# A change to a kernel

A Trainium2 kernel in raw Bass. Each change is traced through the code before it is run; then its result is given, and at the end why.

## The inputs

The reference program's inputs, by name, type and shape:

~~~text
x: float32 [4, 512, 256]
ctx_1024: float32 [4, 64, 256]
L0_attn_q_weight: float32 [256, 16, 16]
L0_attn_v_weight: float32 [256, 16, 16]
L0_attn_out_w: float32 [256, 256]
L0_attn_out_b: float32 [256]
L0_xattn_Wq: float32 [256, 1024]
L0_xattn_bq: float32 [1024]
L0_xattn_Wk: float32 [256, 1024]
L0_xattn_bk: float32 [1024]
L0_xattn_Wv: float32 [256, 1024]
L0_xattn_bv: float32 [1024]
L0_xattn_Wo: float32 [1024, 256]
L0_xattn_bo: float32 [256]
L0_ffn_Ws: float32 [256, 8]
L0_ffn_bs: float32 [8]
L0_ffn_W1: float32 [8, 256, 1024]
L0_ffn_b1: float32 [8, 1024]
L0_ffn_W2: float32 [8, 1024, 256]
L0_ffn_b2: float32 [8, 256]
~~~

## The kernel

This version passes the check below. Parts that the changes do not touch are left out, as marked.

~~~python
def build_program(nc, A, out):
    import concourse.bass as bass
    from concourse import mybir
    from concourse.alu_op_type import AluOpType as ALU
    from contextlib import ExitStack
    import numpy as np
    F32, F32R, BF16 = mybir.dt.float32, mybir.dt.float32r, mybir.dt.bfloat16
    I32, U32 = mybir.dt.int32, mybir.dt.uint32
    ACT = mybir.ActivationFunctionType
    AX = mybir.AxisListType
    P = 128
    T, B, D = A["x"].shape
    ROWS = T * B
    NT = ROWS // P
    NJ = B // P
    MC = D // P
    HS = A["L0_attn_q_weight"].shape[1]
    HD = D // HS
    CB, CK, _ = A["ctx_1024"].shape
# ... lines 20 to 23 left out
    E = A["L0_ffn_Ws"].shape[1]
    CAP = ROWS // E
    F = A["L0_ffn_W1"].shape[2]
    FC = F // P
    NH = CAP // P
# ... lines 29 to 31 left out
    SEARCHES = NBITS // 2
# ... lines 33 to 35 left out
    NV = 5
# ... lines 37 to 46 left out
    class At:
# ... lines 48 to 52 left out
        def within(self, count):
            return not isinstance(self.n, int) or 0 <= self.n < count
        @property
        def slot(self):
# ... lines 57 to 63 left out
    def wait(eng, sem, value):
        if isinstance(value, int) and value <= 0:
            return
        eng.wait_ge(sem, value)
    class Order:
        def __init__(self, eng, sem):
            self.eng, self.sem, self.base, self.k = eng, sem, 0, 0
        def __call__(self, ins):
            self.k += 1
            ins.then_inc(self.sem, 1)
            self.eng.wait_ge(self.sem, self.base + self.k)
# ... lines 75 to 81 left out
    with ctx:
        sem = lambda name: ctx.enter_context(nc.semaphore(name))
        def region(tensors, stack=None):
            got = [(stack or ctx).enter_context(nc.sbuf_tensor(n, s, d)) for n, s, d in tensors]
            return got if len(got) > 1 else got[0]
# ... lines 87 to 97 left out
        blk_ones, blk_tri = region([("blk_ones", [P, P], BF16), ("blk_tri", [P, P], BF16)])
        one_col = region([("one_col", [P, 2], F32)])
        neg_half = region([("neg_half", [P, NT], F32)])
        eps_col, warm = region([("eps_col", [P, 1], F32), ("warm", [P, 1], F32)])
        bias_cols, b1_cols = region([("bias_cols", [P, 3 * NC], F32), ("b1_cols", [P, E * FC], F32)])
        bo_bc, ws_sb, bs_bc = region([("bo_bc", [P, D], F32), ("ws_sb", [P, MC, E], F32), ("bs_bc", [P, E], F32)])
        stats, mv, rstd = region([("stats", [P, NT, 6], F32), ("mv", [P, NT, 2], F32), ("rstd", [P, NT], F32)])
        nmean = region([("nmean", [P, NT], F32)])
        stats3, mv3, rstd3 = region([("stats3", [P, 2, 6], F32), ("mv3", [P, 2, 2], F32), ("rstd3", [P, 2], F32)])
        mx, sums, rsum = region([("mx", [P, 2, HX], F32), ("sums", [P, 2, HX], F32), ("rsum", [P, 2, HX], F32)])
        gates, idx = region([("gates", [P, E, NH], F32), ("idx", [P, E, NH], U32)])
# ... lines 109 to 116 stand in the diff
        nmean3, neg_one = region([("nmean3", [P, 2], F32), ("neg_one", [P, 1], F32)])
        kT = region([("kT", [P, 2, CB * CK], F32)])
        (X,), (onehot, iota_rep, xg) = overlay(
            [("X", [P, NT, D], F32)],
            [("onehot", [P, 2, P, NT], BF16), ("iota_rep", [P, P, NT], BF16), ("xg", [P, 2, NH, D], F32)])
        (V_T,), (h_hi, h_lo) = overlay(
            [("V_T", [P, NC, CB, CK], F32)],
            [("h_hi", [P, FC, CAP], F32R), ("h_lo", [P, FC, CAP], F32R)])
# ... lines 125 to 143 left out
        (WqT, mixT, _, ctxT, Wv, Wo), late, ffn = overlay(
            [("WqT", [P, NC, D], F32), ("mixT", [P, MC, T, P], F32), ("room", [P, 2 * D], F32),
             ("ctxT", [P, MC, CB * CK], F32), ("Wv", [P, MC, HK], F32),
             ("Wo", [P, NC, D], F32)],
            [("prob", [P, 2, HX, CK], F32), ("xn2", [P, 2, D], F32), ("xT_hi", [P, 2, MC, P], F32R),
             ("xT_lo", [P, 2, MC, P], F32R), ("xn3", [P, 2, D], F32),
             ("PT_hi", [P, 2, NC, P], F32R), ("PT_lo", [P, 2, NC, P], F32R)],
# ... lines 151 to 164 stand in the diff
        banks += [q_banks[:, 2 * m:2 * m + 2].rearrange("p a n -> p (a n)") for m in range(2)]
        banks += [bank(i) for i in range(4, 8)]
        ex = banks[7][:, 0:(NP + 1) * HS].rearrange("p (a h) -> p a h", h=HS)
        den = banks[7][:, 128:128 + T * HS].rearrange("p (a h) -> p a h", h=HS)
        rden = banks[7][:, 256:256 + T * HS].rearrange("p (a h) -> p a h", h=HS)
        ld_x = [sem(f"ld_x{j}") for j in range(NJ)]
        ld = {n: sem(f"ld_{n}") for n in ("cols", "ctx", "wqa", "attw", "outb", "small", "wq", "wk", "wv")}
        xn3_stored = sem("xn3_stored")
        x2_stored = sem("x2_stored")
        ident_ready, mask_ready, consts_ready, ones_ready = (
            sem(n) for n in ("ident_ready", "mask_ready", "consts_ready", "ones_ready"))
        pool_order, dve_order = sem("pool_order"), sem("dve_order")
        full = [sem(f"full{b}") for b in range(8)]
        cols_ready, ctxT_ready, owT_ready, MT_ready, Nw_ready = (
            sem(n) for n in ("cols_ready", "ctxT_ready", "owT_ready", "MT_ready", "Nw_ready"))
        WqT_ready, bq_placed, kv_ready = (
            sem(n) for n in ("WqT_ready", "bq_placed", "kv_ready"))
        G_hi_ready, G_ready = (sem(n) for n in ("G_hi_ready", "G_ready"))
        V_ready = sem("V_ready")
        H_hi_ready, H_ready = sem("H_hi_ready"), sem("H_ready")
        var1_ready, rstd1_ready, xn1_ready, xnT_ready, q_ready = (
            sem(n) for n in ("var1_ready", "rstd1_ready", "xn1_ready", "xnT_ready", "q_ready"))
        dif_ready, sq_ready, dist_ready, ex_ready, weighted, summed, scaled, mixed, mixT_ready = (
            sem(n) for n in ("dif_ready", "sq_ready", "dist_ready", "ex_ready", "weighted", "summed", "scaled",
                             "mixed", "mixT_ready"))
        xb_ready, x1_ready, var2_ready, rstd2_ready = (
            sem(n) for n in ("xb_ready", "x1_ready", "var2_ready", "rstd2_ready"))
# ... lines 192 to 201 left out
        def block_turns(what, j):
            bank, by = {"T": (0, xnT_ready), "M": (0, mixT_ready), "q": (2, dif_ready), "y": (0, x1_ready)}[what]
# ... lines 204 to 244 left out
        v3 = lambda ap, a: ap.rearrange("p (a n) -> p a n", a=a)
        raw = lambda ap: ap.bitcast(F32)
# ... lines 247 to 253 left out
        def sp_part1(sp):
            def load_x(j):
                sp.dma_start(X[:, j::NJ, :], x_rows[:, j::NJ, :]).then_inc(ld_x[j], 16)
            load_x(0)
            sp.dma_start(wqa[:], wq_s).then_inc(ld["wqa"], 16)
            sp.dma_start(ctx_sb[:], ctx_rows).then_inc(ld["ctx"], 16)
            sp.dma_start(owa[:], ow_s).then_inc(ld["attw"], 16)
            sp.dma_start(wva[:], wv_s).then_inc(ld["attw"], 16)
            load_x(1)
            load_x(2)
            sp.dma_start(Wq[:], chunked(A["L0_xattn_Wq"])).then_inc(ld["wq"], 16)
            load_x(3)
            sp.dma_start(Wk[:], chunked(A["L0_xattn_Wk"])).then_inc(ld["wk"], 16)
            sp.dma_start(Wv[:], chunked(A["L0_xattn_Wv"])).then_inc(ld["wv"], 16)
            sp.dma_start(Wo[:], chunked(A["L0_xattn_Wo"])).then_inc(xn3_stored, 16)
# ... lines 269 to 284 left out
        def pool_more_tables(pool, order):
# ... lines 286 to 296 left out
            for r in range(SEARCHES):
                ins = g.memset(trials_f[:, r, 1:2], float(4 ** (SEARCHES - 1 - r)))
# ... lines 299 to 308 left out
            g.tensor_scalar(blk_half[:], blk_ones[:], 0.5, None, ALU.mult).then_inc(consts_ready, 1)
        def pool_part1(pool, order):
            g = nc.gpsimd
            def inverse_std(tiles, var_ready, n, done):
# ... lines 313 to 317 left out
                g.tensor_scalar(nmean[:, tiles], nmean[:, tiles], -1.0, None, ALU.mult).then_inc(done, 1)
# ... lines 319 to 325 left out
            for s in range(NJ):
                if s >= 1:
                    pool.wait_ge(scaled, s)
                    g.tensor_tensor(acc[:], acc[:], q[:, (s - 1) % 2], ALU.add).then_inc(mixed, 1)
                pool.wait_ge(xn1_ready, T * (s + 1))
                g.tensor_tensor(X[:, s::NJ, :], X[:, s::NJ, :],
                                outb_bc[:].unsqueeze(1).to_broadcast([P, T, D]), ALU.add).then_inc(xb_ready, 1)
# ... lines 333 to 346 left out
        def act_part1(act):
# ... lines 348 to 356 left out
            def xnT_evac(j):
                for m in range(MC):
                    ps = bank_full(act, f"T{j}{m}")
                    a.activation(xnT[:, m], v3(ps[:], T), ACT.Copy).then_inc(xnT_ready, 1)
            def q_evac(j, *halves):
                if j >= 2:
                    act.wait_ge(mixed, j - 1)
                for m in halves or range(2):
                    ps = bank_full(act, f"q{j}{m}")
                    a.activation(q[:, j % 2, 2 * m:2 * m + 2], v3(ps[:], 2), ACT.Copy).then_inc(q_ready, 1)
# ... lines 367 to 392 left out
            def G_evac(c):
                for h in range(2):
                    ps = bank_full(act, f"G{c}{h}")
                    a.activation(of_head(G_hi, c, h), by_chunk(ps), ACT.Copy, scale=DK ** -0.5).then_inc(G_hi_ready, 1)
# ... lines 397 to 408 left out
            a.activation(ctxT[:], v3(ps[:], MC), ACT.Copy).then_inc(ctxT_ready, 1)
            ps = bank_full(act, "owT")
            a.activation(owT[:], v3(ps[:], MC), ACT.Copy).then_inc(owT_ready, 1)
# ... lines 412 to 415 left out
            a.activation(bias_cols[:], ps[:, 0:3 * NC], ACT.Copy).then_inc(cols_ready, 1)
# ... lines 417 to 449 left out
        def dve_part1(dve, order):
            v = nc.vector
            def statistics(j, var_ready):
                for t in range(T):
                    ins = v.bn_stats(stats[:, t * NJ + j, :], X[:, t * NJ + j, :])
                order(ins)
                for t in range(T):
                    ins = v.bn_aggr(mv[:, t * NJ + j, :], stats[:, t * NJ + j, :])
# ... lines 458 to 465 left out
            def WqT_evac(k):
                ps = v3(bank_full(dve, f"WqT{k}")[:], 2)
                for c in range(2):
                    ins = v.tensor_scalar(WqT[:, 2 * k + c, 0:D - 1], ps[:, c, 0:D - 1], ps[:, c, D - 1:D], None,
# ... lines 470 to 480 left out
            def scale(j):
                dve.wait_ge(summed, j + 1)
                v.tensor_tensor(by_head(acc[:]), by_head(acc[:]),
                                rden.rearrange("p a h -> p (a h)").unsqueeze(2).to_broadcast([P, T * HS, HD]),
                                ALU.mult).then_inc(scaled, 1)
            by_head = lambda ap: ap.rearrange("p a (h d) -> p (a h) d", d=HD)
            def differences(s):
# ... lines 488 to 493 left out
                v.tensor_tensor(w[:, 5:6], q_banks[:, 2:3], Q[:, 1:2], ALU.subtract).then_inc(dif_ready, 1)
            def distances(s):
# ... lines 496 to 498 left out
                v.tensor_reduce(dist[:].rearrange("p a h -> p (a h)"),
                                sq[:].rearrange("p a (h d) -> p (a h) d", d=HD), AX.X, ALU.add).then_inc(dist_ready, 1)
            def weigh(s):
                dve.wait_ge(ex_ready, s + 1)
                for t, first, step in ((0, 0, 1), (1, 4, 1), (2, 1, 2), (3, 2, 1)):
                    ins = v.tensor_reduce(den[:, t], ex[:, first:first + 2 * step + 1:step].rearrange("p a h -> p h a"),
# ... lines 505 to 510 left out
                v.tensor_tensor(by_head(w), by_head(w),
                                ex[:, 0:NP].rearrange("p a h -> p (a h)").unsqueeze(2).to_broadcast([P, NP * HS, HD]),
                                ALU.mult).then_inc(weighted, 1)
            for j in range(NJ):
                dve.wait_ge(ld_x[j], 16)
                statistics(j, var1_ready)
                if j == 1:
                    dve.wait_ge(mask_ready, 1)
                    ps = bank_full(dve, "MT")
                    v.tensor_tensor(MTs[:], v3(ps[:, 0:MC * P], MC), mask16[:].unsqueeze(1).to_broadcast([P, MC, P]),
                                    ALU.mult).then_inc(MT_ready, 1)
# ... lines 522 to 552 left out
            v.tensor_tensor(acc[:], acc[:], q[:, s % 2], ALU.add).then_inc(mixed, 1)
# ... lines 554 to 562 left out
            v.memset(masks[:, 1:2], (1 << LOW_BITS) - 1).then_inc(ones_ready, 1)
# ... lines 564 to 685 left out
        LEAD_T, LEAD, LAG = 3, 2, 1
        steps = lambda a, b: [At(0, k, NJ) for k in range(a, b)]
        DONE = LAG + 1
# ... lines 689 to 698 left out
        def pe_H(pe):
            t = nc.tensor
            def H_chunk(c):
                if c == 0:
                    pe.wait_ge(xn3_stored, 16)
# ... lines 704 to 712 left out
        def act_H(act):
            a = nc.scalar
            def H_chunk(c):
                for m in range(2):
                    ps = bank_full(act, f"H{c}{m}")
                    a.activation(H_hi[:, 2 * m:2 * m + 2, c], v3(ps[:], 2), ACT.Copy).then_inc(H_hi_ready, 1)
            return H_chunk
        def dve_H(dve):
            def H_chunk(c):
                for m in range(2):
                    ps = bank_full(dve, f"H{c}{m}")
                    dve.wait_ge(H_hi_ready, 2 * c + m + 1)
                    nc.vector.tensor_tensor(H_lo[:, 2 * m:2 * m + 2, c], v3(ps[:], 2), raw(H_hi[:, 2 * m:2 * m + 2, c]),
                                            ALU.subtract).then_inc(H_ready, 1)
            return H_chunk
        xn2_ready, T_full, xT_hi_ready, xT_ready = (sem(n) for n in ("xn2_ready", "T_full", "xT_hi_ready", "xT_ready"))
        scores_full, max_ready, shifted, exp_ready, rsum_ready, prob_ready = (
            sem(n) for n in ("scores_full", "max_ready", "shifted", "exp_ready", "rsum_ready", "prob_ready"))
        PT_full, PT_hi_ready, PT_ready = sem("PT_full"), sem("PT_hi_ready"), sem("PT_ready")
# ... lines 732 to 737 stand in the diff
            t.matmul(out_ps, hi, rhs_lo, start=False, stop=False)
            return t.matmul(out_ps, lo, rhs_hi, start=False, stop=last_one)
        def pe_step(pe, k):
            t = nc.tensor
            nxt, new, cur, done = k + LEAD_T, k + LEAD, k, k + (-DONE)
# ... lines 743 to 745 left out
            if cur.within(NT):
                s, n = cur.slot, cur.n
                pe.wait_ge(prob_ready, n + 1)
                wait(pe, PT_ready, 2 * n)
# ... lines 750 to 757 left out
            if nxt.within(NT):
                s, n = nxt.slot, nxt.n
                pe.wait_ge(xn2_ready, n + 1)
                wait(pe, xT_ready, n)
                for m in range(MC):
# ... lines 763 to 769 stand in the diff
                    mm = t.transpose(banks[6][:, D + m * P:D + (m + 1) * P], xn3[:, s, m * P:(m + 1) * P], ident[:])
            mm.then_inc(T_full, 1)
            if new.within(NT):
                s, n, b = new.slot, new.n, new.group
                pe.wait_ge(xT_ready, n + 1)
                wait(pe, shifted, n - 1)
                if n < 2:
                    pe.wait_ge(H_ready, max(H_last[2 * s:2 * s + 2]))
                for g in range(2):
                    cols = slice(g * 512, (g + 1) * 512)
# ... lines 780 to 783 left out
            if cur.within(NT):
                s, n, b = cur.slot, cur.n, cur.group
                wait(pe, x2_ready, n)
# ... lines 787 to 805 left out
        def act_step(act, k, H_chunk):
            a = nc.scalar
            ahead, nxt, new, cur, old, done = k + LEAD_T + 1, k + LEAD_T, k + LEAD, k, k + (-LAG), k + (-DONE)
            if cur.within(NT):
                s, n = cur.slot, cur.n
                for g in range(2):
                    act.wait_ge(PT_full, 2 * n + g + 1)
                    a.activation(PT_hi[:, s, 4 * g:4 * g + 4], v3(banks[4 + g][:], 4), ACT.Copy).then_inc(PT_hi_ready, 1)
            if done.within(NT):
                s, n = done.slot, done.n
                act.wait_ge(T_full, n + DONE + LEAD_T + 1)
                a.activation(xn3T[:, s], v3(banks[6][:, D:2 * D], MC), ACT.Copy).then_inc(xn3T_ready, 1)
            if nxt.within(NT):
                s, n = nxt.slot, nxt.n
                act.wait_ge(T_full, n + 1)
                wait(act, scores_full, n - 1)
                a.activation(xT_hi[:, s], v3(banks[6][:, 0:D], MC), ACT.Copy).then_inc(xT_hi_ready, 1)
            if ahead.within(NT) and ahead.n >= len(H_STEPS):
                s, n = ahead.slot, ahead.n
                act.wait_ge(T_full, n - 1)
                a.activation(xn2[:, s, 0:D - 1], X[:, n, 0:D - 1], ACT.Identity, bias=nmean[:, n:n + 1],
# ... lines 827 to 833 stand in the diff
                a.activation(xn3[:, s], X[:, n, :], ACT.Identity, bias=nmean3[:, s:s + 1],
                             scale=rstd3[:, s:s + 1]).then_inc(xn3_ready, 1)
            if new.within(NT):
                s, n = new.slot, new.n
                if k in H_STEPS and k.n in H_BEFORE_EXP:
                    H_chunk(H_BEFORE_EXP[k.n])
                act.wait_ge(shifted, n + 1)
                a.activation(prob[:, s], prob[:, s], ACT.Exp).then_inc(exp_ready, 1)
        def pool_step(pool, k, order):
            g = nc.gpsimd
            nxt, old, normed = k + LEAD_T, k + (-LAG), k + 1
            if old.within(NT):
# ... lines 846 to 855 stand in the diff
                g.tensor_tensor(prob[:, s], prob[:, s], rsum[:, s].unsqueeze(2).to_broadcast([P, HX, CK]),
                                ALU.mult).then_inc(prob_ready, 1)
            if nxt.within(NT):
                n = nxt.n
                pool.wait_ge(xn2_ready, n + 1)
                g.tensor_tensor(X[:, n, :], X[:, n, :], bo_bc[:], ALU.add).then_inc(x1b_ready, 1)
# ... lines 862 to 864 left out
        W1_loaded, W2_loaded = ([sem(f"{w}_loaded{p}") for p in range(PLACES)] for w in ("W1", "W2"))
        W1_hi_ready, W2_hi_ready, W1_ready, W2_ready, W1_late, W2_late = (
            sem(n) for n in ("W1_hi_ready", "W2_hi_ready", "W1_ready", "W2_ready", "W1_late", "W2_late"))
# ... lines 868 to 879 left out
        def W_high(act, nth):
            e, j, part = half(nth)
            p = e % PLACES
            if j < 2:
                act.wait_ge(scores_full, NJ * (e + 1))
                act.wait_ge(W1_loaded[p], 16)
                nc.scalar.activation(W1_hi[:, part, p], W1_raw[:, part, p], ACT.Copy).then_inc(W1_hi_ready, 1)
            else:
                act.wait_ge(out_full, NJ * (e + 1))
                act.wait_ge(W2_loaded[p], 16)
                nc.scalar.activation(W2_hi[:, p, part], W2_raw[:, p, part], ACT.Copy).then_inc(W2_hi_ready, 1)
        def W_low(pool, nth):
            e, j, part = half(nth)
# ... lines 893 to 897 left out
            nc.gpsimd.tensor_tensor(lo[at], W[at], raw(hi[at]), ALU.subtract).then_inc(ready, 1)
        def dve_step(dve, k, order):
            v = nc.vector
            nxt, new, cur, old, normed = k + LEAD_T, k + LEAD, k, k + (-LAG), k + 1
            if old.within(NT):
# ... lines 903 to 905 left out
                v.tensor_tensor(X[:, n, :], banks[7][:, 0:D], X[:, n, :], ALU.add).then_inc(x2_ready, 1)
                dve.wait_ge(x2_ready, n + 1)
            def PT_low():
                for g in range(2):
                    dve.wait_ge(PT_hi_ready, 2 * cur.n + g + 1)
                    c = slice(4 * g, 4 * g + 4)
                    v.tensor_tensor(PT_lo[:, cur.slot, c], v3(banks[4 + g][:], 4), raw(PT_hi[:, cur.slot, c]),
                                    ALU.subtract).then_inc(PT_ready, 1)
            if not new.within(NT):
# ... lines 915 to 920 stand in the diff
                    dve.wait_ge(exp_ready, normed.n + 1)
                    order(v.tensor_reduce(sums[:, normed.slot], prob[:, normed.slot], AX.X, ALU.add))
                    v.reciprocal(rsum[:, normed.slot], sums[:, normed.slot]).then_inc(rsum_ready, 1)
            else:
                if normed.within(NT):
                    dve.wait_ge(exp_ready, normed.n + 1)
                    last = v.tensor_reduce(sums[:, normed.slot], prob[:, normed.slot], AX.X, ALU.add)
                if old.within(NT):
                    last = v.bn_stats(stats3[:, s], X[:, n, :])
                if old.within(NT) or normed.within(NT):
                    order(last)
                if normed.within(NT):
                    v.reciprocal(rsum[:, normed.slot], sums[:, normed.slot]).then_inc(rsum_ready, 1)
                if old.within(NT):
                    v.bn_aggr(mv3[:, s], stats3[:, s]).then_inc(var3_ready, 1)
                if cur.within(NT):
                    PT_low()
            if nxt.within(NT):
                s, n = nxt.slot, nxt.n
                dve.wait_ge(xT_hi_ready, n + 1)
                v.tensor_tensor(xT_lo[:, s], v3(banks[6][:, 0:D], MC), raw(xT_hi[:, s]), ALU.subtract).then_inc(xT_ready, 1)
            if new.within(NT):
                s, n = new.slot, new.n
                dve.wait_ge(scores_full, n + 1)
                wait(dve, PT_full, 2 * (n - 1))
                for g in range(2):
                    hs = slice(8 * g, 8 * g + 8)
                    ps = v3(sc(s)[g][:], 8)
                    v.tensor_reduce(mx[:, s, hs], ps, AX.X, ALU.max).then_inc(max_ready, 1)
                for g in range(2):
                    hs = slice(8 * g, 8 * g + 8)
                    ps = v3(sc(s)[g][:], 8)
                    dve.wait_ge(max_ready, 2 * n + g + 1)
                    ins = v.tensor_tensor(prob[:, s, hs], ps, mx[:, s, hs].unsqueeze(2).to_broadcast([P, 8, CK]),
                                          ALU.subtract)
# ... lines 956 to 962 stand in the diff
                    sp.wait_ge(x2_ready, n + 1)
                    sp.dma_start(out_rows[:, n - NJ + 1:n + 1, :], X[:, n - NJ + 1:n + 1, :]).then_inc(x2_stored, 16)
                    sp.wait_ge(out_full, n + 1)
                    load_W2(sp, n // NJ)
                if n % NJ == 1:
                    sp.wait_ge(scores_full, NJ * (n // NJ + 1))
                    load_W1(sp, n // NJ)
# ... lines 970 to 973 left out
        def act_part2(act):
            H_of = act_H(act)
            def H_chunk(c):
                for nth, chunks in enumerate(H_BEFORE_ACT):
                    if c == chunks[0]:
                        act.wait_ge(rstd2_ready, nth + 1)
                        wait(act, T_full, nth - 1)
# ... lines 981 to 991 left out
        tried_ready, signs_ready = sem("tried_ready"), sem("signs_ready")
        shifted3, exp3_ready, probs_ready, keysT_full, count_full, count_ready = (
            sem(n) for n in ("shifted3", "exp3_ready", "probs_ready", "keysT_full", "count_full",
                             "count_ready"))
        ranks_ready, offsets_full, pos_ready, posT_full, vals_split = (
            sem(n) for n in ("ranks_ready", "offsets_full", "pos_ready", "posT_full", "vals_split"))
        iota_ready = sem("iota_ready")
        flat3 = lambda ap: ap.rearrange("p a b -> p (a b)")
# ... lines 1000 to 1009 left out
        def dve_part3(dve, order):
            v = nc.vector
            dve.wait_ge(logits_full, DONE)
            order(v.tensor_tensor(logits[:], v3(banks[7][:, D:D + NT * E], NT),
                                  bs_bc[:].unsqueeze(1).to_broadcast([P, NT, E]), ALU.add))
            order(v.tensor_reduce(rowmax[:], logits[:], AX.X, ALU.max))
            v.tensor_tensor(logits[:], logits[:], rowmax[:].unsqueeze(2).to_broadcast([P, NT, E]),
                            ALU.subtract).then_inc(shifted3, 1)
            dve.wait_ge(exp3_ready, 1)
            order(v.tensor_reduce(rowmax[:], logits[:], AX.X, ALU.add))
# ... lines 1020 to 1029 stand in the diff
            dve.wait_ge(tried_ready, 1)
            tried, searched = trials_f[:, 0], high[:]
            for r in range(SEARCHES):
                for b in range(1, 3):
                    ins = v.tensor_scalar(flags_all[:, b - 1], searched, tried[:, b:b + 1], None, ALU.is_ge, ALU.add,
                                          accum_out=cnt[:, b - 1:b])
                ins.then_inc(count_ready, 1)
                new = r + 1 in (HIGH_ROUNDS, SEARCHES)
                if r == 0:
                    v.tensor_tensor(bits[:, 1], patterns, masks[:, 1:2].to_broadcast([P, P]), ALU.bitwise_and)
# ... lines 1040 to 1049 left out
                if not new:
                    v.scalar_tensor_tensor(out=trial[:], in0=steps_f[:, r], scalar=reached[:], in1=known,
                                           op0=ALU.mult, op1=ALU.add).then_inc(tried_ready, 1)
                    dve.wait_ge(tried_ready, r + 2)
                    tried = trial
                else:
                    order(v.scalar_tensor_tensor(out=thr[:], in0=step, scalar=reached[:], in1=tried[:, 0:1],
                                                 op0=ALU.mult, op1=ALU.add))
                if r + 1 == HIGH_ROUNDS:
                    v.scalar_tensor_tensor(out=keys[:], in0=high[:], scalar=thr[:], in1=low[:],
                                           op0=ALU.subtract, op1=ALU.add).then_inc(tried_ready, 1)
                    dve.wait_ge(tried_ready, r + 2)
# ... lines 1062 to 1091 stand in the diff
            v.tensor_scalar(halves[0][:, a:b], second[:, a:b], 0.5, None, ALU.is_lt)
            order(v.tensor_scalar(halves[1][:, a:b], second[:, a:b], 0.5, None, ALU.is_ge))
            for h in range(NH):
                v.tensor_tensor(vals_h[:, a:b, :, h], vals[:, a:b],
                                halves[h][:, a:b].unsqueeze(3).to_broadcast([P, b - a, NT, NV]), ALU.mult)
        def act_part3(act):
            act.wait_ge(shifted3, 1)
            nc.scalar.activation(logits[:], logits[:], ACT.Exp).then_inc(exp3_ready, 1)
# ... lines 1100 to 1111 left out
        def pool_part3(pool, order):
# ... lines 1113 to 1125 left out
            order(g.tensor_tensor(rest[:], rest[:], vals[:, :, :, 3], ALU.subtract))
            g.tensor_copy(vals[:, :, :, 4], rest[:]).then_inc(vals_split, 1)
        def pe_part3(pe):
            t = nc.tensor
            pe.wait_ge(probs_ready, 1)
            t.transpose(banks[0][:, 0:P], flat3(probs[:]), ident[:]).then_inc(keysT_full, 1)
            for r in range(SEARCHES):
                pe.wait_ge(count_ready, r + 1)
                t.matmul(banks[1][:, 0:3], blk_ones[:], cnt[:], start=True, stop=False)
# ... lines 1135 to 1153 stand in the diff
            sp.wait_ge(logits_full, DONE)
            sp.wait_ge(xn3_stored, 16 * NT + 16)
            sp.dma_start(b2_bc[:], row_broadcast(A["L0_ffn_b2"].rearrange("e d -> (e d)"), E * D)
                         .rearrange("p (e d) -> p e d", e=E)).then_inc(b2_loaded, 16)
            for e in range(PLACES, E):
                sp.wait_ge(up_full, (FC // 2) * (e - PLACES + 1))
                load_W1(sp, e)
                sp.wait_ge(down_full, NH * (e - PLACES + 1))
                load_W2(sp, e)
# ... lines 1163 to 1181 stand in the diff
                list_of(x)
            transposes(EXPERTS[0])
            list_of(FIRST_LISTS[-1])
            for k in EXPERTS:
# ... lines 1186 to 1192 stand in the diff
                        bank = banks[f // 2]
                        if f % 2 == 0:
                            wait(pe, h_ready, (FC // 2) * (e - 1) + f // 2 + 1)
# ... lines 1196 to 1201 stand in the diff
                            mm.then_inc(up_full, 1)
                if nxt.within(E):
                    transposes(nxt)
                for h in range(NH):
                    if cur.within(E):
                        e, s = cur.n, cur.slot
                        if h == 0:
                            wait_W2(pe, e)
                        wait(pe, y_ready, NH * (e - 1) + h + 1)
                        for f in range(FC):
                            if h == 0 and f % 2 == 0:
                                pe.wait_ge(h_ready, (FC // 2) * e + f // 2 + 1)
                            hs = slice(h * P, (h + 1) * P)
                            mm = product3(banks[6 + h][:, 0:D], h_hi[:, f, hs], h_lo[:, f, hs], W2_hi[:, p, f], W2_lo[:, p, f],
                                          f == 0, f == FC - 1)
                            if ahead.within(E) and h == NH - 1 and f == FC // 2 - 1:
                                list_of(ahead)
                        mm.then_inc(down_full, 1)
        def act_part4(act):
            a = nc.scalar
            def xgT_high(x):
# ... lines 1223 to 1229 stand in the diff
                if cur.within(E):
                    e = cur.n
                    for g in range(FC // 2):
                        n = (FC // 2) * e + g
                        act.wait_ge(up_full, n + 1)
                        wait(act, h_ready, n - 1)
                        for f in (2 * g, 2 * g + 1):
                            ins = a.activation(hbuf[:, g % 2, f % 2], banks[g][:, (f % 2) * CAP:(f % 2 + 1) * CAP],
                                               ACT.Gelu_apprx_tanh, bias=b1_cols[:, e * FC + f:e * FC + f + 1])
                        ins.then_inc(gelu_ready, 1)
                if nxt.within(E):
                    xgT_high(nxt)
                if cur.within(E) and PLACES <= (k + 3).n < E:
# ... lines 1243 to 1245 left out
                    for m in range(MC):
                        a.activation(W1_hi[:, m, p], W1_raw[:, m, p], ACT.Copy).then_inc(W1_hi_ready, 1)
                    act.wait_ge(W2_loaded[p], 32)
                    for part in (slice(0, FC // 2), slice(FC // 2, FC)):
                        a.activation(W2_hi[:, p, part], W2_raw[:, p, part], ACT.Copy).then_inc(W2_hi_ready, 1)
        def pool_part4(pool, order):
            g = nc.gpsimd
            def gather(x):
                e, s = x.n, x.slot
                pool.wait_ge(idx_ready, e + 1)
                wait(pool, xgT_full, e - 1)
# ... lines 1257 to 1263 stand in the diff
            for k in EXPERTS:
                nxt2, cur = k + 2, k
                if nxt2.within(E):
                    gather(nxt2)
                if cur.within(E):
# ... lines 1269 to 1271 left out
                    for h in range(NH):
                        pool.wait_ge(y_ready, NH * e + h + 1)
                        if h == 0:
                            wait(pool, added, 16 * NH * e)
                        g.indirect_dma_start(out_flat, bass.IndirectOffsetOnAxis(ap=idx[:, e, h:h + 1], axis=0),
                                             ybuf[:, h], None, bounds_check=ROWS - 1, oob_is_err=True,
                                             compute_op=ALU.add).then_inc(added, 16)
            pool.wait_ge(added, 16 * NH * E)
        def dve_part4(dve, order):
            v = nc.vector
            dve.wait_ge(iota_ready, 1)
            def outputs(e):
                dve.wait_ge(b2_loaded, 16)
                wait(dve, added, 16 * NH * e)
                for h in range(NH):
                    ins = v.tensor_scalar(ybuf[:, h], b2_bc[:, e], gates[:, e, h:h + 1], None, ALU.mult)
                ins.then_inc(yb_ready, 1)
                dve.wait_ge(yb_ready, e + 1)
                for h in range(NH):
                    dve.wait_ge(down_full, NH * e + h + 1)
                    v.scalar_tensor_tensor(out=ybuf[:, h], in0=banks[6 + h][:, 0:D], scalar=gates[:, e, h:h + 1],
                                           in1=ybuf[:, h], op0=ALU.mult, op1=ALU.add).then_inc(y_ready, 1)
            LOW_AT = [[(1, 3)], [(2, 3)], [(1, 4), (2, 4)], [(1, 5)], [(2, 5), (1, 6)], [(2, 6), (1, 7)], [(2, 7)], []]
            def W_low_late(layer, e):
                p = e % PLACES
                W, hi, lo, hi_ready, late = ((W1_raw, W1_hi, W1_lo, W1_hi_ready, W1_late) if layer == 1 else
                                             (W2_raw, W2_hi, W2_lo, W2_hi_ready, W2_late))
                dve.wait_ge(hi_ready, 2 * (e + 1))
                at = (slice(None), slice(None), p) if layer == 1 else (slice(None), p)
# ... lines 1301 to 1308 stand in the diff
                order(v.tensor_copy(list_sb[:, s], v3(banks[5][:, 0:NH * NV], NH)))
                v.scalar_tensor_tensor(out=idx[:, e], in0=list_sb[:, s, :, 0], scalar=float(P), in1=list_sb[:, s, :, 1],
                                       op0=ALU.mult, op1=ALU.add).then_inc(idx_ready, 1)
# ... lines 1312 to 1320 stand in the diff
            split_vals_beside_pool(2, E, order)
            onehot_of(FIRST_LISTS[2])
            onehot_of(FIRST_LISTS[3])
            read_list(FIRST_LISTS[2])
            xgT_low(EXPERTS[0])
            read_list(FIRST_LISTS[3])
            for k in EXPERTS:
                ahead, nxt, cur = k + LISTS_AHEAD, k + 1, k
                if cur.within(E):
                    e = cur.n
                    for g_ in range(FC // 2):
                        n = (FC // 2) * e + g_
                        dve.wait_ge(gelu_ready, n + 1)
                        if g_ == 0:
                            wait(dve, down_full, NH * e)
                        fs = slice(2 * g_, 2 * g_ + 2)
                        v.tensor_copy(h_hi[:, fs], hbuf[:, g_ % 2]).then_inc(h_hi_ready, 1)
                        dve.wait_ge(h_hi_ready, n + 1)
                        v.tensor_tensor(h_lo[:, fs], hbuf[:, g_ % 2], raw(h_hi[:, fs]), ALU.subtract).then_inc(h_ready, 1)
# ... lines 1340 to 1399 left out
~~~

## The check

Each version is built for the chip and then run in the instruction-level simulator with its race detector on. The run must end, and the outputs must be finite and agree with the reference within bounds. A version can fail by a data race, a semaphore race, a deadlock, NaN or inf, wrong values, a read of memory that it has not written, or a refusal by the build. The simulator fills memory that was never written with NaN and refuses most reads of bytes that still belong to an earlier tile.

## Change 1, to the kernel above

~~~diff
--- before.py
+++ after.py
@@ -109,8 +109,7 @@
         trials_f, steps_f, turned = region([("trials_f", [P, SEARCHES, 5], F32), ("steps_f", [P, SEARCHES, 5], F32),
                                             ("turned", [P, 5], F32)])
         blk_half, sgn, signs = region([("blk_half", [P, P], BF16), ("sgn", [P, 1], BF16), ("signs", [P, P], BF16)])
-        masks, bits, high, low = region([("masks", [P, 2], I32), ("bits", [P, 2, P], I32), ("high", [P, P], F32),
-                                         ("low", [P, P], F32)])
+        masks, high, low = region([("masks", [P, 2], I32), ("high", [P, P], F32), ("low", [P, P], F32)])
         probs = region([("probs", [P, E, NT], F32)])
         flags_all = region([("flags_all", [P, 3, P], BF16)])
         xn3T = region([("xn3T", [P, 2, MC, P], F32)])
@@ -151,14 +150,13 @@
             [("xgT_hi", [P, 2, MC, CAP], F32R), ("xgT_lo", [P, 2, MC, CAP], F32R), ("hbuf", [P, 2, 2, CAP], F32),
              ("ybuf", [P, 2, D], F32), ("keys", [P, P], F32), ("thr", [P, 1], F32), ("trial", [P, 5], F32),
              ("base", [P, 5], F32), ("reached", [P, 1], F32), ("flags", [P, 3], F32),
-             ("cnt", [P, 3], BF16), ("gt", [P, P], F32),
-             ("eq", [P, P], F32), ("rank_gt", [P, P], F32), ("rank_eq", [P, P], F32), ("ones_f", [P, P], F32),
+             ("cnt", [P, 3], BF16), ("taken", [P, 2, P], F32), ("ranks", [P, 2, P], F32), ("ones_f", [P, 2, P], F32),
              ("offs", [P, 4], F32), ("vals", [P, E, NT, NV], BF16), ("vals_h", [P, E, NT, NH, NV], BF16),
              ("posm", [P, E, NT], BF16), ("second", [P, E, NT], F32), ("list_sb", [P, 2, NH, NV], F32),
              ("rest", [P, E, NT], F32), ("b2_bc", [P, E, D], F32), ("logits", [P, NT, E], F32), ("rowmax", [P, NT], F32)])
         prob, xn2, xT_hi, xT_lo, xn3, PT_hi, PT_lo = late
-        (xgT_hi, xgT_lo, hbuf, ybuf, keys, thr, trial, base, reached, flags, cnt, gt, eq,
-         rank_gt, rank_eq, ones_f, offs, vals, vals_h, posm, second, list_sb, rest, b2_bc, logits, rowmax) = ffn
+        (xgT_hi, xgT_lo, hbuf, ybuf, keys, thr, trial, base, reached, flags, cnt, taken,
+         ranks, ones_f, offs, vals, vals_h, posm, second, list_sb, rest, b2_bc, logits, rowmax) = ffn
         bank = lambda i: ctx.enter_context(nc.psum_tensor(f"bank{i}", [P, 512], F32))
         banks = [bank(0), bank(1)]
         q_banks = ctx.enter_context(nc.psum_tensor("q_banks", [P, T, D], F32))
@@ -732,6 +730,9 @@
         x1b_ready, out_full, x2_ready, var3_ready, rstd3_ready, xn3_ready = (
             sem(n) for n in ("x1b_ready", "out_full", "x2_ready", "var3_ready", "rstd3_ready", "xn3_ready"))
         xn3T_ready, logits_full = sem("xn3T_ready"), sem("logits_full")
+        last_xn3_ready = sem("last_xn3_ready")
+        def xn3_of(n):
+            return (xn3_ready, n + 1) if n < NT - 1 else (last_xn3_ready, 1)
         def product3(out_ps, hi, lo, rhs_hi, rhs_lo, first, last_one):
             t = nc.tensor
             t.matmul(out_ps, hi, rhs_hi, start=first, stop=False)
@@ -763,7 +764,7 @@
                     mm = t.transpose(banks[6][:, m * P:(m + 1) * P], xn2[:, s, m * P:(m + 1) * P], ident[:])
             if done.within(NT):
                 s, n = done.slot, done.n
-                pe.wait_ge(xn3_ready, n + 1)
+                pe.wait_ge(*xn3_of(n))
                 if not nxt.within(NT):
                     pe.wait_ge(xT_ready, NT)
                 for m in range(MC):
@@ -827,7 +828,7 @@
                              scale=rstd[:, n:n + 1]).then_inc(xn2_ready, 1)
             for nth in halves_at(k):
                 W_high(act, nth)
-            if old.within(NT):
+            if old.within(NT - 1):
                 s, n = old.slot, old.n
                 act.wait_ge(rstd3_ready, n + 1)
                 act.wait_ge(xn3_stored, 16 * n + 16)
@@ -846,10 +847,14 @@
                 s, n = old.slot, old.n
                 pool.wait_ge(var3_ready, n + 1)
                 order(g.tensor_tensor(rstd3[:, s:s + 1], mv3[:, s, 1:2], eps_col[:], ALU.add))
-                g.tensor_tensor(nmean3[:, s:s + 1], mv3[:, s, 0:1], neg_one[:], ALU.mult)
-                order(g.tensor_tensor(rstd3[:, s:s + 1], rstd3[:, s:s + 1], neg_half[:, 0:1], ALU.pow))
-                g.tensor_tensor(nmean3[:, s:s + 1], nmean3[:, s:s + 1], rstd3[:, s:s + 1],
-                                ALU.mult).then_inc(rstd3_ready, 1)
+                if n == NT - 1:
+                    g.tensor_tensor(rstd3[:, s:s + 1], rstd3[:, s:s + 1], neg_half[:, 0:1],
+                                    ALU.pow).then_inc(rstd3_ready, 1)
+                else:
+                    g.tensor_tensor(nmean3[:, s:s + 1], mv3[:, s, 0:1], neg_one[:], ALU.mult)
+                    order(g.tensor_tensor(rstd3[:, s:s + 1], rstd3[:, s:s + 1], neg_half[:, 0:1], ALU.pow))
+                    g.tensor_tensor(nmean3[:, s:s + 1], nmean3[:, s:s + 1], rstd3[:, s:s + 1],
+                                    ALU.mult).then_inc(rstd3_ready, 1)
             if normed.within(NT):
                 s, n = normed.slot, normed.n
                 pool.wait_ge(rsum_ready, n + 1)
@@ -915,6 +920,12 @@
                 if old.within(NT):
                     order(v.bn_stats(stats3[:, s], X[:, n, :]))
                     v.bn_aggr(mv3[:, s], stats3[:, s]).then_inc(var3_ready, 1)
+                    if n == NT - 1:
+                        dve.wait_ge(var3_ready, NT)
+                        dve.wait_ge(rstd3_ready, NT)
+                        dve.wait_ge(xn3_stored, 16 * NT)
+                        v.tensor_scalar(xn3[:, s], X[:, n, :], mv3[:, s, 0:1], rstd3[:, s:s + 1], ALU.subtract,
+                                        ALU.mult).then_inc(last_xn3_ready, 1)
                 if cur.within(NT):
                     PT_low()
                 if normed.within(NT):
@@ -956,7 +967,7 @@
                 ins.then_inc(shifted, 1)
         def sp_part2(sp):
             for n in range(NT):
-                sp.wait_ge(xn3_ready, n + 1)
+                sp.wait_ge(*xn3_of(n))
                 sp.wait_ge(xn3_stored, 16 * n + 16)
                 sp.dma_start(xn3_tiles[:, n, :], xn3[:, n % 2]).then_inc(xn3_stored, 16)
                 if n % NJ == NJ - 1:
@@ -1020,10 +1031,12 @@
             order(v.reciprocal(rowmax[:], rowmax[:]))
             v.tensor_tensor(probs[:].rearrange("p e i -> p i e"), logits[:],
                             rowmax[:].unsqueeze(2).to_broadcast([P, NT, E]), ALU.mult).then_inc(probs_ready, 1)
-            v.memset(ones_f[:], 1.0)
+            order(v.memset(ones_f[:], 1.0))
+            v.memset(ones_f[:, 1, 0:1], 0.0)
             dve.wait_ge(keysT_full, 1)
             dve.wait_ge(ones_ready, 1)
             patterns = banks[0][:, 0:P].bitcast(I32)
+            bits = v3(banks[0][:, P:3 * P].bitcast(I32), 2)
             order(v.tensor_tensor(bits[:, 0], patterns, masks[:, 0:1].to_broadcast([P, P]), ALU.bitwise_and))
             v.memset(cnt[:, 2:3], float(P // 2))
             v.tensor_copy(high[:], bits[:, 0]).then_inc(tried_ready, 1)
@@ -1062,30 +1075,28 @@
                     tried, searched = trials_f[:, r + 1], keys[:]
             t_f = thr[:]
             dve.wait_ge(xn3_stored, 16 * NT + 16)
-            v.tensor_scalar(gt[:], keys[:], t_f, None, ALU.is_gt)
-            order(v.tensor_scalar(eq[:], keys[:], t_f, None, ALU.is_equal))
-            v.tensor_tensor_scan(rank_gt[:], ones_f[:], gt[:], 0.0, ALU.mult, ALU.add)
-            order(v.tensor_tensor_scan(rank_eq[:], ones_f[:], eq[:], 0.0, ALU.mult, ALU.add))
-            v.tensor_copy(cnt[:, 0:1], rank_gt[:, P - 1:P])
-            v.tensor_copy(cnt[:, 1:2], rank_eq[:, P - 1:P]).then_inc(ranks_ready, 1)
+            v.tensor_scalar(taken[:, 0], keys[:], t_f, None, ALU.is_gt)
+            order(v.tensor_scalar(taken[:, 1], keys[:], t_f, None, ALU.is_equal))
+            order(v.tensor_tensor_scan(flat3(ranks[:]), flat3(ones_f[:]), flat3(taken[:]), 0.0, ALU.mult, ALU.add))
+            v.tensor_copy(cnt[:, 0:2], ranks[:, :, P - 1]).then_inc(ranks_ready, 1)
             dve.wait_ge(offsets_full, 1)
-            order(v.tensor_copy(offs[:, 0:3], banks[1][:, 8:11]))
-            order(v.tensor_tensor(offs[:, 1:2], offs[:, 1:2], offs[:, 2:3], ALU.add))
-            v.scalar_tensor_tensor(out=rank_gt[:], in0=rank_gt[:], scalar=offs[:, 0:1], in1=gt[:], op0=ALU.add, op1=ALU.mult)
-            order(v.scalar_tensor_tensor(out=rank_eq[:], in0=rank_eq[:], scalar=offs[:, 1:2], in1=eq[:],
-                                         op0=ALU.add, op1=ALU.mult))
-            v.tensor_tensor(keys[:], rank_gt[:], rank_eq[:], ALU.add).then_inc(pos_ready, 1)
+            order(v.tensor_copy(offs[:, 0:2], banks[1][:, 8:10]))
+            for k in range(2):
+                ins = v.scalar_tensor_tensor(out=ranks[:, k], in0=ranks[:, k], scalar=offs[:, k:k + 1], in1=taken[:, k],
+                                             op0=ALU.add, op1=ALU.mult)
+            order(ins)
+            v.tensor_tensor(keys[:], ranks[:, 0], ranks[:, 1], ALU.add).then_inc(pos_ready, 1)
             dve.wait_ge(posT_full, 1)
             posT = v3(banks[0][:, 0:P], E)
             order(v.tensor_scalar(second[:], posT, P + 0.5, None, ALU.is_ge))
             order(v.scalar_tensor_tensor(out=posm[:], in0=second[:], scalar=-float(P), in1=posT, op0=ALU.mult, op1=ALU.add))
             dve.wait_ge(vals_split, 1)
-            split_vals(0, 2, order)
-        def split_vals(a, b, order):
-            v = nc.vector
-            both = second[:, a:b].unsqueeze(3).to_broadcast([P, b - a, NT, NV])
-            order(v.tensor_tensor(vals_h[:, a:b, :, 1], vals[:, a:b], both, ALU.mult))
-            v.tensor_tensor(vals_h[:, a:b, :, 0], vals[:, a:b], vals_h[:, a:b, :, 1], ALU.subtract)
+            split_vals_by_position(0)
+        def split_vals_by_position(e):
+            posT = v3(banks[0][:, 0:P], E)[:, e].unsqueeze(2).to_broadcast([P, NT, NV])
+            for h, op in enumerate((ALU.is_lt, ALU.is_ge)):
+                nc.vector.scalar_tensor_tensor(out=vals_h[:, e, :, h], in0=posT, scalar=P + 0.5, in1=vals[:, e],
+                                               op0=op, op1=ALU.mult)
         def split_vals_beside_pool(a, b, order):
             v = nc.vector
             halves = [v3(banks[1][:, (h + 1) * P:(h + 2) * P], E) for h in range(NH)]
@@ -1135,19 +1146,27 @@
                 pe.wait_ge(signs_ready, r + 1)
                 t.matmul(banks[1][:, 2:3], blk_half[:], sgn[:], start=False, stop=True).then_inc(count_full, 1)
             pe.wait_ge(ranks_ready, 1)
-            t.matmul(banks[1][:, 8:10], blk_tri[:], cnt[:, 0:2], start=True, stop=True)
-            t.matmul(banks[1][:, 10:11], blk_ones[:], cnt[:, 0:1], start=True, stop=True).then_inc(offsets_full, 1)
+            t.matmul(banks[1][:, 8:10], blk_tri[:], cnt[:, 0:2], start=True, stop=False)
+            t.matmul(banks[1][:, 9:10], blk_ones[:], cnt[:, 0:1], start=False, stop=True).then_inc(offsets_full, 1)
             pe.wait_ge(pos_ready, 1)
             t.transpose(banks[0][:, 0:P], keys[:], ident[:]).then_inc(posT_full, 1)
         onehot_ready, list_full, idx_ready, gates_ready = (
             sem(n) for n in ("onehot_ready", "list_full", "idx_ready", "gates_ready"))
-        gathered = [sem("gathered0"), sem("gathered1")]
+        gathered = [[sem(f"gathered{s}{h}") for h in range(NH)] for s in range(2)]
         xgT_full, xgT_hi_ready, xgT_ready = sem("xgT_full"), sem("xgT_hi_ready"), sem("xgT_ready")
         gelu_ready, h_hi_ready, h_ready, y_ready, yb_ready, b2_loaded = (
             sem(n) for n in ("gelu_ready", "h_hi_ready", "h_ready", "y_ready", "yb_ready", "b2_loaded"))
         up_full, down_full = sem("up_full"), sem("down_full")
         added = sem("added")
         EXPERTS = [At(0, e, 2) for e in range(E)]
+        def xgT_parts(e):
+            return MC + e
+        def xgT_bank(e, m):
+            return banks[3][:, 0:CAP] if e == 0 and m > 0 else banks[4][:, m * CAP:(m + 1) * CAP]
+        def chunks_of(e):
+            if e == 0:
+                return [(slice(m, m + 1), xgT_bank(e, m).unsqueeze(1)) for m in range(MC)]
+            return [(slice(0, MC), v3(banks[4][:], MC))]
         LISTS_AHEAD = 4
         FIRST_LISTS = [At(0, e, 2) for e in range(LISTS_AHEAD)]
         def sp_part4(sp):
@@ -1163,19 +1182,22 @@
         def pe_part4(pe):
             t = nc.tensor
             def list_of(x):
-                pe.wait_ge(onehot_ready, x.n + 1)
+                pe.wait_ge(onehot_ready, x.n + 1 if x.n == 0 else x.n + 2)
                 wait(pe, gates_ready, x.n)
                 for i in range(NT):
+                    if x.n == 0 and i == NT // 2:
+                        pe.wait_ge(onehot_ready, 2)
                     mm = t.matmul(banks[5][:, 0:NH * NV], onehot[:, x.slot, :, i],
                                   vals_h[:, x.n, i].rearrange("p h v -> p (h v)"), start=i == 0, stop=i == NT - 1)
                 mm.then_inc(list_full, 1)
             def transposes(x):
                 e, s = x.n, x.slot
-                pe.wait_ge(gathered[s], 32 * (e // 2 + 1))
-                wait(pe, xgT_ready, e)
-                for m in range(MC):
-                    for h in range(NH):
-                        mm = t.transpose(banks[4][:, m * CAP + h * P:m * CAP + (h + 1) * P],
+                if e > 0:
+                    pe.wait_ge(xgT_ready, xgT_parts(e - 1))
+                for h in range(NH):
+                    pe.wait_ge(gathered[s][h], 16 * (e // 2 + 1))
+                    for m in range(MC):
+                        mm = t.transpose(xgT_bank(e, m)[:, h * P:(h + 1) * P],
                                          xg[:, s, h, m * P:(m + 1) * P], ident[:])
                 mm.then_inc(xgT_full, 1)
             for x in FIRST_LISTS[:-1]:
@@ -1186,7 +1208,7 @@
                 ahead, nxt, cur = k + LISTS_AHEAD, k + 1, k
                 if cur.within(E):
                     e, s = cur.n, cur.slot
-                    pe.wait_ge(xgT_ready, e + 1)
+                    pe.wait_ge(xgT_ready, xgT_parts(e) if e > 0 else 1)
                     p = e % PLACES
                     wait_W1(pe, e)
                     for f in range(FC):
@@ -1196,6 +1218,8 @@
                         o = bank[:, (f % 2) * CAP:(f % 2 + 1) * CAP]
                         fs = slice(f * P, (f + 1) * P)
                         for m in range(MC):
+                            if e == 0 and f == 0 and m == MC - 1:
+                                pe.wait_ge(xgT_ready, xgT_parts(0))
                             mm = product3(o, W1_hi[:, m, p, fs], W1_lo[:, m, p, fs], xgT_hi[:, s, m], xgT_lo[:, s, m],
                                           m == 0, m == MC - 1)
                         if f % 2:
@@ -1223,7 +1247,8 @@
                 e, s = x.n, x.slot
                 act.wait_ge(xgT_full, e + 1)
                 wait(act, up_full, (FC // 2) * (e - 1))
-                a.activation(xgT_hi[:, s], v3(banks[4][:], MC), ACT.Copy).then_inc(xgT_hi_ready, 1)
+                for m, bank in chunks_of(e):
+                    a.activation(xgT_hi[:, s, m], bank, ACT.Copy).then_inc(xgT_hi_ready, 1)
             xgT_high(EXPERTS[0])
             for k in EXPERTS:
                 nxt, cur = k + 1, k
@@ -1257,7 +1282,7 @@
                 for h in range(NH):
                     g.indirect_dma_start(xg[:, s, h], None, xn3_dram,
                                          bass.IndirectOffsetOnAxis(ap=idx[:, e, h:h + 1], axis=0),
-                                         bounds_check=ROWS - 1, oob_is_err=False).then_inc(gathered[s], 16)
+                                         bounds_check=ROWS - 1, oob_is_err=False).then_inc(gathered[s][h], 16)
             pool.wait_ge(xn3_stored, 16 * NT + 16)
             gather(EXPERTS[0])
             gather(EXPERTS[1])
@@ -1301,8 +1326,11 @@
                 v.tensor_tensor(lo[at], W[at], raw(hi[at]), ALU.subtract).then_inc(late, 1)
             def onehot_of(x):
                 wait(dve, list_full, x.n - 1)
-                v.tensor_tensor(onehot[:, x.slot], posm[:, x.n].unsqueeze(1).to_broadcast([P, P, NT]), iota_rep[:],
-                                ALU.is_equal).then_inc(onehot_ready, 1)
+                for part in (slice(0, NT // 2), slice(NT // 2, NT)) if x.n == 0 else (slice(0, NT),):
+                    tiles = part.stop - part.start
+                    v.tensor_tensor(onehot[:, x.slot, :, part],
+                                    posm[:, x.n, part].unsqueeze(1).to_broadcast([P, P, tiles]), iota_rep[:, :, part],
+                                    ALU.is_equal).then_inc(onehot_ready, 1)
             def read_list(x):
                 e, s = x.n, x.slot
                 dve.wait_ge(list_full, e + 1)
@@ -1312,9 +1340,12 @@
                 v.tensor_reduce(gates[:, e], list_sb[:, s, :, 2:NV], AX.X, ALU.add).then_inc(gates_ready, 1)
             def xgT_low(x):
                 e, s = x.n, x.slot
-                dve.wait_ge(xgT_hi_ready, e + 1)
-                v.tensor_tensor(xgT_lo[:, s], v3(banks[4][:], MC), raw(xgT_hi[:, s]), ALU.subtract).then_inc(xgT_ready, 1)
+                for m, bank in chunks_of(e):
+                    dve.wait_ge(xgT_hi_ready, m.stop if e == 0 else xgT_parts(e))
+                    v.tensor_tensor(xgT_lo[:, s, m], bank, raw(xgT_hi[:, s, m]),
+                                    ALU.subtract).then_inc(xgT_ready, 1)
             onehot_of(FIRST_LISTS[0])
+            split_vals_by_position(1)
             onehot_of(FIRST_LISTS[1])
             read_list(FIRST_LISTS[0])
             read_list(FIRST_LISTS[1])
~~~

### Trace

1. Hunks in order, without judgement.
 - `bits` leaves SBUF. `gt`, `eq`, `rank_gt`, `rank_eq` and `ones_f [P,P]` become `taken`, `ranks` and `ones_f`, each `[P,2,P]`, in the `ffn` overlay.
 - New semaphore `last_xn3_ready` and helper `xn3_of`, used by PE and SP. ACT stops at tile NT-2, Pool shortens its last tile, and DVE writes the last `xn3`.
 - `bits` becomes a view of `banks[0][:, P:3*P]`.
 - One scan over 256 elements, one two-column copy into `cnt`, two `offs` columns, a loop over `k`, and `split_vals_by_position`.
 - The offset matmuls accumulate in `banks[1]` column 9.
 - `gathered` becomes 2x2 semaphores. Expert 0's `xgT` is spread over banks 4 and 3, with `xgT_parts` counts.
 - `onehot_of` expert 0 is in two halves. `split_vals_by_position(1)` is added in part 4.

2. Sizes. Banks of 512 floats split as 2D give D=256, MC=2. Eight heads per 512 floats give CK=64, HX=16. Part 2 uses two groups of four chunks, NC=8. T=4 (`den` over t=0..3) and the four `load_x` calls (NJ=4) give NT=16. `probs` transposes as E*NT=128, so E=8, CAP=256, NH=2.

3. Does the moved `ffn` layout put an early write on a live `xn3`? Taking the lists in order, `late` has `prob` 0-8192, `xn2` to 10240, `xT_hi` to 12288, `xT_lo` to 14336, `xn3` 14336-16384. Tile 15 is slot 1, 15360-16384. In `ffn`, `xgT_hi`, `xgT_lo`, `hbuf` and `ybuf` end at 14336, `keys` at 14848, and the small columns near 14914. `taken` then covers about 14914-15938, `ranks` to 16962, `ones_f` to 17986. The memset of `ones_f`, which precedes `dve.wait_ge(xn3_stored, 16 * NT + 16)`, starts above 16384, as before. `taken` and `ranks` touch slot 1, but are first written after that wait. `keys` lies on slot 0, whose last store (tile 14) DVE has awaited with `16 * NT`. Later buffers shift by 512 bytes; the end, near 32 KB, stays under `late`'s 32768. The overlay code is left out, so small padding is not known, but a few bytes change nothing.

4. Last `xn3`, step k=16, old n=15, s=1. DVE takes the branch `if not new.within(NT)` since new is 18. `bn_aggr` raises `var3_ready` to 16 and DVE waits for 16. Pool adds eps under `order`, then `pow` raises `rstd3_ready` to 16. DVE reads `mv3` mean and `rstd3`: (x-mean)*rstd, the same value as scale*x + (-mean*rstd). Both scalars are F32 `[P,1]` in SBUF.

5. Is slot 1 free for that write? Readers of tile 13 are SP's store and PE's transposes. Wo gives 16 and stores 0..14 give 240, total 256 = `16 * NT`; the store of 13 is included. PE transposes tile 13 at step 15, done=13, before the out matmuls of cur=15 in that same step. The wait guarding DVE's read of `banks[7]` is in left-out lines, but `x2_ready` 16 consumes that result. The Trainium skill's TensorE page says MATMULs complete in program order, so result 15 implies those transposes. ACT's old write is ordered through SP's wait.

6. Deadlock or ambiguous count? Store 15 is issued only after `last_xn3_ready` 1, hence after DVE's wait; store 14 needs `xn3_ready` 15, given by ACT at step 15. SP at n=13 waits for `scores_full` 16, produced at PE step 13. No printed wait among these needs DVE's last write. PE waits `last_xn3_ready` at step 17. ACT's `old.within(NT - 1)` removes precisely tile 15. `order` counts at build time, so fewer Pool orders do not disturb later values.

7. `bits` in PSUM. Writes are int32, four bytes, by VectorE; the skill's PSUM page permits 4-byte writes and at most one PSUM tensor input. `patterns` is in PSUM and `masks` in SBUF, so the rule holds. `high` is copied by DVE. The copy into `low` is in left-out lines 1040-1049, so its engine is not visible. PE writes bank 0 again only after `pos_ready`; the count matmuls use bank 1. No printed access collides.

8. Scan. The `memset` of `ones_f[:, 1, 0:1]` follows an `order`, so the overwrite is sequenced, and the ordered `bits` write covers it before reading. At element 128 the state is 0*state + eq[0], so the second half restarts. Column 127 of each half gives both counts, at most 128, exact in BF16. The scan is ordered before the copy.

9. Offsets. `start=True` on 8:10 sets columns 8 and 9; the second matmul, `start=False` on 9:10, adds blk_ones*gt to blk_tri*eq. Old `offs[1]` was that sum. Both writes are on PE and in program order, with the increment on the last. The `k` loop touches disjoint halves; `order(ins)` on the second covers the first on the FIFO queue before `keys` is formed.

10. `split_vals_by_position(0)` multiplies by pos<128.5 and pos>=128.5, equal to the old split for every position including 0. One PSUM input, SBUF `vals` after `vals_split`. Call (1) in part 4 reads bank 0 later. Can PE's first up-matmul into bank 0 overtake it? PE waits `xgT_ready` 1, raised by `xgT_low`, which is behind the call on DVE's strict FIFO. It cannot.

11. Onehot counts: expert 0 makes 1 and 2, expert 1 makes 3, expert 2 makes 4, expert 7 makes 9 = x.n+2. For expert 0 PE waits 1, then 2 at i=8, before reading tiles 8..15. The halves are disjoint in the last dimension. `vals_h[:, 0]` precedes count 1 and `vals_h[:, 1]` precedes count 3.

12. Gathers. Expert e in slot s adds 16 to each of the two semaphores, so PE needs 16*(e//2+1): 16 for 0, 32 for 2, 64 for 7. Gather e waits `xgT_full` e-1, so expert e-2's transposes, which consumed its semaphore, are finished. One DMA per semaphore in flight answers the warning on shared semaphores.

13. Expert 0 in two banks. PE fills bank 4 (m=0) and bank 3 (m=1) and signals after all. ACT reads bank 4, raises 1, reads bank 3, raises 2. DVE waits 1 for bank 4 while ACT is in bank 3, then waits 2 for bank 3. The skill makes same-bank reads by ScalarE and VectorE a collision; here each bank is handed over by a wait. Counts: e=0 gives 2, e=1 gives 3, e=7 gives 9 = MC+e. PE starts e=0 at 1 and waits 2 before m=1 of f=0; later f need nothing more. `transposes(1)` waits 2 and e=2 waits 3. Any up-write to bank 3 also follows count 2. Earlier bank 3 data belonged to parts long drained before `logits_full`. Shapes are `[P,1,CAP]` for chunks and `[P,MC,CAP]` otherwise.

14. Nothing printed breaks. The riskiest new access is DVE's write of `xn3` slot 1, closed by `dve.wait_ge(xn3_stored, 16 * NT)` and the out result of tile 15. The remaining doubt is in left-out lines using `bits` or the old names. The forecast is a pass.

Verdict before the run: it passes the check (chance of passing: 86 in 100).

### Result

The version passed the check.

## Why change 1 passed

A near version failed with a data race:

~~~text
PsumBankConflict: PSUM bank conflict (core 0): DVE READ(bank4) and the earlier Activation READ(bank4) both use PSUM bank 4, partitions 0-31, and nothing orders them: the earlier instruction is Activation instruction #263 and engine DVE is only synchronized with Activation instructions through #262.
Prior Instruction I-1230 : ACT Activation out=[dt.float32r@xgT_hi_set+256:[[1024, 128], [1, 256]]] in=[dt.float32@bank4_set+256:[[512, 128], [1, 256]], 0, 1, 0] func=ActivationFunctionType.Copy  update:S[xgT_hi_ready]++1
[cut]
~~~

From that version to this one:

~~~diff
--- before.py
+++ after.py
@@ -1162,6 +1162,10 @@
         def xgT_parts(e):
             return MC + e
+        def xgT_bank(e, m):
+            return banks[3][:, 0:CAP] if e == 0 and m > 0 else banks[4][:, m * CAP:(m + 1) * CAP]
         def chunks_of(e):
-            return [slice(m, m + 1) for m in range(MC)] if e == 0 else [slice(0, MC)]
+            if e == 0:
+                return [(slice(m, m + 1), xgT_bank(e, m).unsqueeze(1)) for m in range(MC)]
+            return [(slice(0, MC), v3(banks[4][:], MC))]
         LISTS_AHEAD = 4
         FIRST_LISTS = [At(0, e, 2) for e in range(LISTS_AHEAD)]
@@ -1194,5 +1198,5 @@
                     pe.wait_ge(gathered[s][h], 16 * (e // 2 + 1))
                     for m in range(MC):
-                        mm = t.transpose(banks[4][:, m * CAP + h * P:m * CAP + (h + 1) * P],
+                        mm = t.transpose(xgT_bank(e, m)[:, h * P:(h + 1) * P],
                                          xg[:, s, h, m * P:(m + 1) * P], ident[:])
                 mm.then_inc(xgT_full, 1)
@@ -1244,6 +1248,6 @@
                 act.wait_ge(xgT_full, e + 1)
                 wait(act, up_full, (FC // 2) * (e - 1))
-                for m in chunks_of(e):
-                    a.activation(xgT_hi[:, s, m], v3(banks[4][:], MC)[:, m], ACT.Copy).then_inc(xgT_hi_ready, 1)
+                for m, bank in chunks_of(e):
+                    a.activation(xgT_hi[:, s, m], bank, ACT.Copy).then_inc(xgT_hi_ready, 1)
             xgT_high(EXPERTS[0])
             for k in EXPERTS:
@@ -1337,7 +1341,7 @@
             def xgT_low(x):
                 e, s = x.n, x.slot
-                for m in chunks_of(e):
+                for m, bank in chunks_of(e):
                     dve.wait_ge(xgT_hi_ready, m.stop if e == 0 else xgT_parts(e))
-                    v.tensor_tensor(xgT_lo[:, s, m], v3(banks[4][:], MC)[:, m], raw(xgT_hi[:, s, m]),
+                    v.tensor_tensor(xgT_lo[:, s, m], bank, raw(xgT_hi[:, s, m]),
                                     ALU.subtract).then_inc(xgT_ready, 1)
             onehot_of(FIRST_LISTS[0])
~~~

The easiest place to break is expert 0's split hand-over from ACT to DVE. ACT converts chunk 0 and raises `xgT_hi_ready` to 1. DVE then waits only for `m.stop`, which is 1, and reads chunk 0 while ACT may be reading chunk 1.

In the near version both chunks lay in bank 4. The message names Activation instruction #263, I-1230, whose input is `bank4_set+256`, the m=1 half. DVE was synchronized only through #262, which is likely the m=0 copy. The columns were disjoint, but the bank and partitions 0-31 were the same. The message and the Trainium skill's PSUM page agree on the rule: ScalarE and VectorE reads of one bank and quadrant must be ordered, reads against reads included.

Here `return banks[3][:, 0:CAP] if e == 0 and m > 0 else banks[4][:, m * CAP:(m + 1) * CAP]` puts chunk 1 in bank 3. `transposes`, `xgT_high` and `xgT_low` all take that address. DVE's read of bank 4 follows count 1, and its read of bank 3 follows count 2, which is ACT's last expert 0 copy.

Later experts use one chunk and wait for `xgT_parts(e)`. PE refills bank 4 for expert 1 only after `xgT_ready` reaches `xgT_parts(0)`, which is 2, so ACT's next read follows DVE's last one.

The trace in hindsight. Step 13 decided it: it named the same-bank read collision and closed it with the two banks and the counts 1 and 2, then 3 for expert 1 and 9 for expert 7. Step 14 ranked the DVE write of `xn3` slot 1 as riskier; the near run shows that the bank hand-over was the place that had broken. Step 5 leaned on the left-out wait before the read of `banks[7]`, step 7 on the left-out copy into `low`, and step 13 on an unprinted history of bank 3 ("long drained"). The pass settles for this check the doubts about left-out uses of `bits` and the old names; it settles nothing about the chip.

To carry over. When one hand-over between ScalarE and VectorE is split into chunks with a wait per chunk, check that chunks in flight together lie in different PSUM banks (or quadrants), because disjoint columns of one bank still collide, reads included.
